# A change to a kernel

A Trainium2 kernel in raw Bass for eight cores. Each change is traced through the code before it is run; then its result is given, and at the end why.

## The inputs

From the reference program:

~~~python
kernel_name = 'mk_prb_d1_jaxref_4096_321ca8'
def setup_inputs(seed: int = 0):
    np.random.seed(seed)
    _w = jnp.asarray
    def _L0_attn_setup():
        import jax, jax.numpy as jnp
        import numpy as np
        H = 4096
        NH = 32
        QR = 1536
        KVR = 512
        RD = 64
        ND = 128
        VD = 128
        QK = RD + ND
        EPS = 1e-06
        THETA = 10000.0
        B, S = (2, 1024)
        def rmsnorm(x, w):
            norm = jnp.sqrt(jnp.sum(x * x, axis=-1, keepdims=True)) * x.shape[-1] ** (-0.5)
            return x / (norm + EPS) * w
        def rope_cos_sin(seq_len):
            inv_freq = 1.0 / THETA ** (jnp.arange(0, RD, 2, dtype=jnp.float32) / RD)
            t = jnp.arange(seq_len, dtype=jnp.float32)
            freqs = jnp.outer(t, inv_freq)
            emb = jnp.concatenate([freqs, freqs], -1)
            return (jnp.cos(emb), jnpp_cos_sin_dummy() if False else jnp.sin(emb))
        def rotate_half(x):
            x1, x2 = jnp.split(x, 2, axis=-1)
            return jnp.concatenate([-x2, x1], axis=-1)
        key = jax.random.key(seed)
        ks = jax.random.split(key, 8)
        sc = 0.02
        return {'hidden_states': jax.random.normal(ks[0], (B, S, H), jnp.float32), 'w_qa': jax.random.normal(ks[1], (H, QR), jnp.float32) * sc, 'g_qa': jnp.ones((QR,), jnp.float32), 'w_qb': jax.random.normal(ks[2], (QR, NH * QK), jnp.float32) * sc, 'w_kva': jax.random.normal(ks[3], (H, KVR + RD), jnp.float32) * sc, 'g_kva': jnp.ones((KVR,), jnp.float32), 'w_kvb': jax.random.normal(ks[4], (KVR, NH * (ND + VD)), jnp.float32) * sc, 'w_o': jax.random.normal(ks[5], (NH * VD, H), jnp.float32) * sc}
    _L0_attn_in = _L0_attn_setup()
    def _L0_ffn_setup():
        import jax, jax.numpy as jnp
        import numpy as np
        OUT, IN, RANK = (4096, 4096, 1024)
        B, T = (4, 4096)
        key = jax.random.key(seed)
        kx, ku, ks, kv = jax.random.split(key, 4)
        x = jax.random.normal(kx, (B, T, IN), dtype=jnp.float32)
        U = jax.random.normal(ku, (OUT, RANK), dtype=jnp.float32) / np.sqrt(OUT)
        S = jax.random.uniform(ks, (RANK,), dtype=jnp.float32, minval=0.1, maxval=10.0)
        S = jnp.sort(S)[::-1]
        V = jax.random.normal(kv, (IN, RANK), dtype=jnp.float32) / np.sqrt(IN)
        return {'x': x, 'U': U, 'S': S, 'V': V}
    _L0_ffn_in = _L0_ffn_setup()
    _d = {
        "L0_attn_hidden_states": _L0_attn_in["hidden_states"],
        "L0_attn_w_qa": _L0_attn_in["w_qa"],
        "L0_attn_g_qa": _L0_attn_in["g_qa"],
        "L0_attn_w_qb": _L0_attn_in["w_qb"],
        "L0_attn_w_kva": _L0_attn_in["w_kva"],
        "L0_attn_g_kva": _L0_attn_in["g_kva"],
        "L0_attn_w_kvb": _L0_attn_in["w_kvb"],
        "L0_attn_w_o": _L0_attn_in["w_o"],
        "L0_ffn_U": _L0_ffn_in["U"],
        "L0_ffn_S": _L0_ffn_in["S"],
        "L0_ffn_V": _L0_ffn_in["V"],
    }
    _x0 = _d["L0_attn_hidden_states"]
    _d["L0_attn_hidden_states"] = jax.random.normal(jax.random.fold_in(jax.random.key(seed), 1), (2, 4096, 4096), dtype=_x0.dtype)
    del _x0
    return _d
~~~

## The kernel

This version passes the check below. Parts that the changes do not touch are left out, as marked.

~~~python
import itertools
import math
import numpy as np
from contextlib import ExitStack
import concourse.bass as bass
import concourse.mybir as mybir
from concourse.bass_utils import run_bass_kernel_spmd
F32 = mybir.dt.float32
BF16 = mybir.dt.bfloat16
AF = mybir.ActivationFunctionType
ALU = mybir.AluOpType
AX = mybir.AxisListType
class Cfg:
    def __init__(self, D=4096, QR=1536, KVR=512, NH=32, RANK=1024,
# ... lines 15 to 20 left out
        self.QRC = QR // 128
# ... lines 22 to 33 left out
        self.SCALE = self.QK ** (-0.5)
        assert T_own % 512 == 0 and T_batch % 256 == 0
FULL = Cfg()
# ... lines 37 to 52 stand in the diff
        return 2 * p - 1 if k else 2 * p
    return p if name == "V" and k >= 4 else p + 1
def side_unit(p, i):
    for s in sorted(START):
        name, k = START[s]
        if s <= i < s + steps_of(name):
            who = owner(p, s)
            if 0 <= who < (2 * NPAIR if name == "l" else NPAIR):
                return name, who, 0 if name == "l" else k, i - s
    return None
def ends(p, i):
# ... lines 64 to 83 stand in the diff
        "kv_mm", "cs_mm", "ncs_done", "z_done", "mean_done", "sq_done", "add_done", "fold_done", "zsq_done",
        "zs_mm", "xs_mm", "rot_mm", "msq_done", "var_done", "chain", "d_done", "kc_done",
        "rcos_done", "rsin_done", "rsum_done", "kr_done", "krd_done",
        "qv_mm", "red_done", "csq_mm", "ncq_done", "q_ev", "qsq_done", "zq_mm", "qchain",
# ... lines 88 to 96 stand in the diff
    nc = bass.Bass("TRN2", target_bir_lowering=False)
    C = cfg
    def din(name, shape):
        return nc.dram_tensor(name, list(shape), F32, kind="ExternalInput").ap()
    NT, NO, DC, NH, KS = C.TSB, C.TSO, C.DC, C.NH, C.KS
    TO, TB = C.T_own, C.T_batch
    QRC, KVC, RC, NQC = C.QRC, C.KVC, C.RC, C.NQC
# ... lines 104 to 110 stand in the diff
    xo_in = din("xo", (TO, C.D))
    wkva_in = din("wkva", (128, DC * 640))
    wqv_in = din("wqv", (NW, 128, DC * 128))
    gs_in = din("gs", (128, QRC + KVC + RC))
    tab_in = din("tab", (NKN, 64, 1024))
    own_tab_in = din("own_tab", (128, 2 * TO))
    perm2_in = din("perm2d", (128, 128))
    wq_in = din("wq", (NPAIR, 128, QRC * 384))
# ... lines 119 to 124 left out
    with ExitStack() as top:
        E = top.enter_context
        S = {n: E(nc.semaphore(n)) for n in SEMS}
        BASE = 16512
        def at(off, name, cols, dt, parts=128):
            return nc.alloc_sbuf_tensor_at(name, [parts, cols], dt, offset=BASE + off)
        class Area:
            def __init__(self, off):
                self.off = off
            def put(self, name, cols, dt):
                t = at(self.off, name, cols, dt)
                self.off += -(-cols * (4 if dt is F32 else 2) // 32) * 32
                return t
# ... lines 138 to 140 left out
        ones_bf = a.put("ones_bf", 128, BF16)
# ... lines 142 to 152 left out
        A_MB, A_LV, A_T, A_COS, A_X, A_W = 83456, 87552, 91648, 100864, 104960, 170496
# ... lines 154 to 158 left out
        sin2 = at(A_COS + 2 * TO, "sin2", TO, BF16)
# ... lines 160 to 183 left out
        zs_ps = p1.enter_context(nc.psum_tensor("zsps", [128, 512], F32))
        xs_ps = p1.enter_context(nc.psum_tensor("xsps", [128, 512], F32))
# ... lines 186 to 195 left out
        qnope = [a.put(f"qnope{i}", 2048, BF16) for i in range(2)]
        qr = [a.put(f"qr{i}", 1024, BF16) for i in range(2)]
        qraw = a.put("qraw", 1024, BF16)
        qcos = a.put("qcos", 1024, BF16)
        qsin = a.put("qsin", 1024, BF16)
        sqt = [a.put(f"sqt{i}", 1024, BF16) for i in range(2)]
        qsq2 = a.put("qsq2", 1024, BF16)
        kfold = a.put("kfold", 1024, BF16)
        qfold = a.put("qfold", 1024, BF16)
        rfold = a.put("rfold", 512, BF16)
        A_TAIL = a.off
        PT = [a.put(f"PT{i}", 1024, BF16) for i in range(4)]
        acc = a.put("acc", 1024, F32)
        hl = a.put("hl", 2048, BF16)
        avraw = a.put("avraw", 1024, F32)
# ... lines 211 to 217 stand in the diff
        gbias = [gbuf[:, 10:11], gbuf[:, 11:12]]
        p3 = ExitStack()
        s_ps = p3.enter_context(nc.psum_tensor("sps", [128, 2048], F32))
        av_ps = p3.enter_context(nc.psum_tensor("avps", [128, 1024], F32))
# ... lines 222 to 226 left out
        assert A_X + 65536 + 8192 <= A_TAIL
# ... lines 228 to 230 left out
        out_ps = [p4.enter_context(nc.psum_tensor(f"outps{i}", [128, 512], F32)) for i in range(4)]
# ... lines 232 to 240 left out
            e.wait_ge(S[f"w_in{tile_slot(m)}"], 16 * ((m - 2) // 4 + 1 if m >= 2 else 1))
        def unit_bank(u):
            if u < HEAD and u % 3:
# ... lines 244 to 254 stand in the diff
            return max(4 * u, 2) if u < HEAD else 4 * u + 2
        def key_slot(p, g):
            return (NKN * p + g) % KSLOTS * 1024
        def unit_home(name, who, k):
            if name == "K":
                s = key_slot(who, k)
                return kring[:, s:s + 512], kring[:, s + 512:s + 1024]
            if name == "V":
                return vring[:, k * 1024:k * 1024 + 512], vring[:, k * 1024 + 512:(k + 1) * 1024]
            if name == "n":
                t = qnope[who % 2]
                return t[:, k * 512:k * 512 + 512], t[:, 1024 + k * 512:1536 + k * 512]
            return qraw[:, 0:512], qraw[:, 512:1024]
        def pool_program(e):
# ... lines 269 to 290 left out
            for m in range(NW):
                if 2 <= m < 6:
                    e.wait_ge(S["kv_mm"], 5 * NKN)
# ... lines 294 to 300 left out
            def load_wq(p):
                if p >= 1:
                    e.wait_ge(S["sd_mm"], all_of(UNIT["n", p - 1, 1]))
                e.dma_start(out=wq[:], in_=wq_in[p]).then_inc(S["wq_in"], 16)
            def load_wk(p):
                if p >= 1:
                    e.wait_ge(S["sd_mm"], all_of(UNIT["K", p - 1, NKN - 1]))
                e.dma_start(out=wk[:], in_=wk_in[p]).then_inc(S["wk_in"], 16)
            def load_wv(p):
                if p >= 1:
                    e.wait_ge(S["sd_mm"], all_of(UNIT["V", p - 1, NKN - 1]))
# ... lines 312 to 376 left out
        def vector_program(e):
# ... lines 378 to 490 left out
            def column_sums(m):
# ... lines 492 to 494 left out
                e.tensor_reduce(red[m % 2][:], ring[tile_slot(m)][:].rearrange("p (c m) -> p m c", c=DC),
                                axis=AX.X, op=ALU.add).then_inc(S["red_done"], 1)
# ... lines 497 to 508 left out
            for n in range(2 * QRC):
                if n == 4:
                    e.wait_ge(S["krs_mm"], 1)
                    e.reduce_max(krm, rot_ps[:], axis=AX.X).then_inc(S["krm_done"], 1)
# ... lines 513 to 522 left out
            for hf in range(2):
                e.wait_ge(S["qchain"], 4 * hf + 2)
                e.scalar_tensor_tensor(rqB[hf][:], vtmp[:] if hf else tA[:], C.EPS_RMS, rqB[hf][:],
                                       ALU.mult, ALU.add).then_inc(S["qd_done"], 1)
            for n in range(2 * QRC, 2 * NW):
# ... lines 528 to 530 left out
                if n == 2 * QRC:
                    e.wait_ge(S["zq_mm"], 2 * QRC)
# ... lines 533 to 536 left out
                e.scalar_tensor_tensor(vtmp[:], mB[hf][:], ncq[:, m:m + 1], kvt[n % 4],
                                       ALU.mult, ALU.add).then_inc(S["vt_done"], 1)
                e.wait_ge(S["vt_done"], n + 1 - 2 * QRC)
                lo = (m - QRC) * TO + hf * 512
                e.scalar_tensor_tensor(h1sT[:, lo:lo + 512], vtmp[:], Sv[:, m - QRC:m - QRC + 1],
                                       lnv[hf][:], ALU.mult, ALU.mult).then_inc(S["q_ev"], 1)
                if hf == 0 and m + 1 < NW:
                    column_sums(m + 1)
                if n == 2 * QRC:
                    e.wait_ge(S["qchain"], 8)
                k = 3 * (n - 2 * QRC)
                for i in range(k, min(k + 3, 2 * QRC)):
# ... lines 549 to 589 stand in the diff
                    e.wait_ge(S["km_done"], (NKN - 1) * p + g - 1)
                e.tensor_tensor(kfold[:], kfold[:], sqt[g % 2][:], ALU.max
                                ).then_inc(S["km_done"], 1)
            def normalize(n):
                e.wait_ge(S["r_done"], n + 1)
# ... lines 595 to 597 left out
                if n >= 2 and not last:
                    e.wait_ge(S[f"o_out{n % 2}"], 16 * (n // 2))
# ... lines 600 to 619 stand in the diff
                e.scalar_tensor_tensor(gmax, gprod[:, 0:1], 1e-18, gprod[:, 1:2], ALU.max, ALU.max
# ... lines 621 to 627 stand in the diff
                if J % 32 == 0:
                    return
                e.wait_ge(S["exp_done"], J + 1)
                done = next(sums)
                if J % 32 > 1:
                    e.wait_ge(S["acc_done"], done)
                elif J > 32:
                    e.wait_ge(S["hl_done"], J // 32 * 2)
                e.tensor_tensor(acc[:], PT[(J - 1) % 4][:] if J % 32 == 1 else acc[:], PT[J % 4][:],
                                ALU.add).then_inc(S["acc_done"], 1)
            def split_sums(n):
                e.wait_ge(S["acc_done"], 31 * (n + 1))
                if n >= 1:
                    e.wait_ge(S["sd_mm"], all_of(UNIT["l", n - 1, 0]))
                e.tensor_copy(hl[:, 0:1024], acc[:]).then_inc(S["hl_done"], 1)
                e.wait_ge(S["hl_done"], 2 * n + 1)
                e.tensor_tensor(hl[:, 1024:2048], acc[:], hl[:, 0:1024], ALU.subtract
                                ).then_inc(S["hl_done"], 1)
            def evict_values(n):
                e.wait_ge(S["av_mm"], 64 * (n + 1))
                if n >= 1:
# ... lines 649 to 669 stand in the diff
                for i in range(ITS):
# ... lines 671 to 710 stand in the diff
                e.wait_ge(S[f"xres_in{n % 4}"], 16 * (n // 4 + 1))
                if n >= 4:
                    e.wait_ge(S[f"out_q{n % 4}"], 16 * (n // 4))
                e.tensor_tensor(stage[n % 4][:], out_ps[n % 4][:], xres[n % 4][:], ALU.add
                                ).then_inc(S["out_ev"], 1)
        def scalar_program(e):
            e.wait_ge(S["memset_done"], len(const_vals) + 2)
            def squares(s, k):
# ... lines 719 to 721 left out
                elif s >= 1:
# ... lines 723 to 738 left out
            def chain_first(s):
                c = 7 * s
                e.wait_ge(S["var_done"], s + 1)
                e.activation(lnv[s % 2][:], tA[:], AF.Ln, bias=C.EPS_LN).then_inc(S["chain"], 1)
# ... lines 743 to 751 left out
            def chain_second(s):
# ... lines 753 to 755 left out
                e.activation(tB[:], tB[:], AF.Ln).then_inc(S["chain"], 1)
# ... lines 757 to 795 left out
            for n in range(2 * QRC):
# ... lines 797 to 801 left out
                else:
                    e.wait_ge(S["add_done"], 15 * NKN)
# ... lines 804 to 807 left out
            for hf in range(2):
                e.wait_ge(S["zq_mm"], 2 * QRC)
                if hf == 0:
                    e.wait_ge(S["kr_done"], NKN)
                e.activation(rqB[hf][:], (zs_ps, xs_ps)[hf][:], AF.Ln, scale=1.0 / C.QR, bias=1e-18
# ... lines 813 to 820 left out
                e.activation(rqB[hf][:], rqB[hf][:], AF.Ln).then_inc(S["qchain"], 1)
                e.wait_ge(S["qchain"], 4 * hf + 3)
                e.activation(rqB[hf][:], rqB[hf][:], AF.Exp, scale=-1.0).then_inc(S["qchain"], 1)
            for m in range(QRC + 1, NW):
# ... lines 825 to 836 stand in the diff
            def guard_root(p):
                e.wait_ge(S["gmax_done"], p + 1)
                e.activation(gln, gmax, AF.Ln).then_inc(S["gln_done"], 1)
                e.wait_ge(S["gln_done"], p + 1)
                e.activation(gexp, gln, AF.Exp, scale=0.5, bias=math.log(1.01 * C.SCALE)
                             ).then_inc(S["gexp_done"], 1)
            def evict_values(n):
                e.wait_ge(S["av_mm"], 64 * (n + 1))
                if n >= 1:
                    e.wait_ge(S["o_done"], n)
                e.activation(avraw[:, 0:512], av_ps[:, 0:512], AF.Identity
                             ).then_inc(S["avx_ev"], 1)
# ... lines 849 to 861 stand in the diff
                    e.wait_ge(S["km_done"], (NKN - 1) * p)
                elif g >= 3:
                    e.wait_ge(S["km_done"], (NKN - 1) * p + g - 2)
# ... lines 865 to 874 stand in the diff
            for p in range(NPAIR):
# ... lines 876 to 895 stand in the diff
                        e.wait_ge(S["gb_done"], p + 1)
                    if I >= 4:
                        J = I - 4
                        e.wait_ge(S["av_mm"], 2 * (J + 1))
                        e.wait_ge(S["acc_done"], 31 * (J // 32) + max(J % 32, 1))
# ... lines 901 to 906 stand in the diff
            e.wait_ge(S["memset_done"], len(const_vals) + 2)
            for c in range(DC):
# ... lines 909 to 911 left out
                for i in (4, 0, 1, 2, 3):
                    w = w_kva[:, c * 640 + i * 128:c * 640 + i * 128 + 128]
                    m1 = e.matmul(xs_ps[:, i:i + 1], w, ones_bf[:, 0:1], start=(c == 0 and i == 4),
                                  stop=(c == DC - 1), skip_group_check=True)
                    mm = e.matmul(kvt[i], w, xb[0][:, c * 512:(c + 1) * 512], start=(c == 0),
                                  stop=(c == DC - 1))
                    if c == DC - 1:
                        mm.then_inc(S["kv_mm"], 1)
            m1.then_inc(S["cs_mm"], 1)
            def token_sums(s):
# ... lines 922 to 924 left out
                for i in range(KVC):
                    mm = e.matmul(zs_ps[:], ones_bf[:], zsqt[:, i * 512:(i + 1) * 512],
                                  start=(i == 0), stop=(i == KVC - 1))
                mm.then_inc(S["zs_mm"], 1)
# ... lines 929 to 941 left out
            for s in range(1, NKN):
                for i in (4, 0, 1, 2, 3):
# ... lines 944 to 946 left out
                    for c in range(DC):
                        if i == 4 and c % 8 == 0:
                            wait_x(e, s, c)
                        mm = e.matmul(kvt[i], w_kva[:, c * 640 + i * 128:c * 640 + i * 128 + 128],
                                      xb[s % 2][:, c * 512:(c + 1) * 512], start=(c == 0),
                                      stop=(c == DC - 1))
                    mm.then_inc(S["kv_mm"], 1)
                    if i == 4:
                        token_sums(s - 1)
            def query_sums(n):
                e.wait_ge(S["qsq_done"], n + 1)
                if n < 2:
                    e.wait_ge(S["chain" if n == 0 else "var_done"], 7 * NKN if n == 0 else NKN)
                e.matmul((zs_ps, xs_ps)[n % 2][:], ones_bf[:], qsqt[n % 4][:], start=(n < 2),
                         stop=(n >= 2 * QRC - 2), skip_group_check=True).then_inc(S["zq_mm"], 1)
            for n in range(2 * NW):
# ... lines 963 to 969 left out
                for c in range(DC):
                    mm = e.matmul(kvt[n % 4], ring[tile_slot(m)][:, c * 128:(c + 1) * 128],
# ... lines 972 to 974 left out
                if hf == 1:
# ... lines 976 to 981 left out
                    e.matmul(kvt[4][:, m:m + 1], red[m % 2][:], ones_f32[:, 0:1], start=True, stop=True,
                             skip_group_check=True).then_inc(S["csq_mm"], 1)
# ... lines 984 to 987 left out
                if n == 3:
                    e.wait_ge(S["krx_done"], NKN - 1)
                    e.wait_ge(S["rsin_done"], NKN)
                    e.matmul(rot_ps[:], ones_bf[64:128, :], rt[0][64:128, :], start=True, stop=True
                             ).then_inc(S["krs_mm"], 1)
            def rows(to0, to1, w0, x0, w1, x1, start, stop):
                m0 = e.matmul(to0, w0[0:64, :], x0[0:64, :], start=start, stop=stop,
                              skip_group_check=True)
                m1 = e.matmul(to1, w1[64:128, :], x1[64:128, :], start=start, stop=stop,
                              skip_group_check=True)
                return m0, m1
            def open_unit(u, depth):
                if u >= depth:
                    wait_unit_empty(e, u - depth)
            def close_part(u, part, mm):
                mm[0].then_inc(S["sd_mm"], 1)
                mm[1].then_inc(S["sd_mm"], 1)
            def swap_wait(u):
                e.wait_ge(S["sd_mm"], half_of(u))
            def key_part(p, g, part):
                u = UNIT["K", p, g]
                bank = unit_bank(u)
                X, Y = (bank[:, 0:512], bank[:, 512:1024])[::1 - 2 * part]
                if part:
                    swap_wait(u)
# ... lines 1013 to 1016 left out
                for c in range(KVC):
                    w = [wk[:, c * 256 + h * 128:c * 256 + h * 128 + 128] for h in range(2)]
                    tok = k_cnT[:, c * TB + g * 512:c * TB + g * 512 + 512]
                    mm = rows(X, Y, w[part], tok, w[1 - part], tok, c == 0 and not part,
                              c == KVC - 1 and part == 1)
                close_part(u, part, mm)
            def value_part(p, g, part):
                u = UNIT["V", p, g]
                bank = unit_bank(u)
                X, Y = (bank[:, 0:512], bank[:, 512:1024])[::1 - 2 * part]
                if part:
                    swap_wait(u)
                else:
                    open_unit(u, 3 if u < HEAD else 1)
                    if g == 0:
                        e.wait_ge(S["wv_in"], 16 * (p + 1))
                for t in range(2):
                    for c in range(KVC):
# ... lines 1035 to 1037 left out
                        mm = rows(X[:, t * 256:(t + 1) * 256], Y[:, t * 256:(t + 1) * 256],
                                  tok[part], w, tok[1 - part], w, t == 0 and c == 0 and not part,
                                  t == 1 and c == KVC - 1 and part == 1)
                close_part(u, part, mm)
# ... lines 1042 to 1062 stand in the diff
                bank = unit_bank(u)
                X, Y = (bank[:, 0:512], bank[:, 512:1024])[::1 - 2 * part]
                if part:
                    swap_wait(u)
                else:
                    open_unit(u, 3 if u < HEAD else 1)
                    wait_unit_empty(e, UNIT["rope", p, 0])
                tok = [qraw[:, b * 512:b * 512 + 512] for b in range(2)]
                close_part(u, part, rows(X, Y, perm2, tok[part], perm2, tok[1 - part],
                                         not part, part == 1))
            def sums_part(n, part):
                u = UNIT["l", n, 0]
                bank = unit_bank(u)
                X, Y = (bank[:, 0:512], bank[:, 512:1024])[::1 - 2 * part]
                if part:
                    swap_wait(u)
                else:
                    open_unit(u, 1)
                    e.wait_ge(S["hl_done"], 2 * n + 2)
                for k in range(2):
                    r = [hl[:, k * 1024 + h * 512:k * 1024 + h * 512 + 512] for h in range(2)]
# ... lines 1084 to 1116 stand in the diff
                    wait_unit_empty(e, HEAD - 2)
                    wait_unit_empty(e, HEAD - 1)
                    e.wait_ge(S["krd_done"], NKN)
                if I >= 2:
                    e.wait_ge(S["exp_done"], I - 1)
                half = i // 32
# ... lines 1123 to 1125 left out
                q = [qnope[p % 2][:, half * 1024 + h * 512:half * 1024 + h * 512 + 512] for h in range(2)]
                rk_ = kr2[:, kt * 128:(kt + 1) * 128]
                rq_ = qr[p % 2][:, half * 512:half * 512 + 512]
                rows(b[:, 0:512], b[:, 512:1024], k[0], q[0], k[1], q[1], True, False)
                mm = rows(b[:, 0:512], b[:, 512:1024], rk_, rq_, rk_, rq_, False, False)
                mm[0].then_inc(S["sc_first"], 1)
                mm[1].then_inc(S["sc_first"], 1)
            def scores_second(I):
                p, i, kt = I // ITS, I % ITS, I % 32
                half = i // 32
# ... lines 1136 to 1140 left out
                mm = rows(b[:, 512:1024], b[:, 0:512], k[1], q[1], k[0], q[0], False, True)
                mm[0].then_inc(S["s_mm"], 1)
                mm[1].then_inc(S["s_mm"], 1)
            def values_first(J):
                p, kt = J // ITS, J % 32
                if p == NPAIR - 1 and J % ITS < 32 and kt % 4 == 0 and kt >= 16:
                    wait_unit_empty(e, UNIT["V", p, kt // 4])
# ... lines 1148 to 1158 left out
                mm = rows(av_ps[:, 0:512], av_ps[:, 512:1024], v[0], r[0], v[1], r[1],
                          kt == 0, False)
                mm[0].then_inc(S["a1_done"], 1)
                mm[1].then_inc(S["a1_done"], 1)
            def values_second(J):
# ... lines 1164 to 1167 left out
                mm = rows(av_ps[:, 512:1024], av_ps[:, 0:512], v[1], r[1], v[0], r[0],
                          False, kt == 31)
                mm[0].then_inc(S["av_mm"], 1)
                mm[1].then_inc(S["av_mm"], 1)
            def side_part(name, who, k, part):
                if name == "K":
                    key_part(who, k, part)
                elif name == "V":
                    value_part(who, k, part)
                elif name == "perm":
# ... lines 1178 to 1189 stand in the diff
                if unit and unit[0] in ("rope", "n"):
                    query_piece(*unit)
                elif unit:
                    side_part(*unit)
            e.wait_ge(S["qnorm_done"], 2 * QRC)
            e.wait_ge(S["qchain"], 8)
            e.wait_ge(S["krm_done"], 1)
            for n, (name, k) in enumerate(HEAD_START):
                if n == 1:
                    e.wait_ge(S["q_ev"], 2 * NW - 2)
                elif n == 2:
# ... lines 1201 to 1220 left out
            def head_products(n, lo, hi):
                j, t = n // NO, n % NO
                for c in range(lo, hi):
                    mm = e.matmul(out_ps[n % 4][:], oT[t // 4][:, c * 512 + t % 4 * 128:
                                                               c * 512 + t % 4 * 128 + 128],
                                  wo[j % 2][:, c * 512:(c + 1) * 512], start=False, stop=(c == NH - 1))
                if hi == NH:
                    mm.then_inc(S["out_mm"], 1)
# ... lines 1229 to 1268 left out
def make_perm():
    perm = np.zeros((64, 64), dtype=np.float32)
# ... lines 1271 to 1277 left out
def make_in_map(cfg, weights, x_full, r):
# ... lines 1279 to 1282 left out
    NB, TO = cfg.T_batch // 512, cfg.T_own
# ... lines 1284 to 1293 left out
def kernel(L0_attn_hidden_states, L0_attn_w_qa, L0_attn_g_qa, L0_attn_w_qb,
# ... lines 1295 to 1300 left out
    qb = np.concatenate([qb[..., 0, :128], qb[..., 1, :128], qb[..., 0, 128:], qb[..., 1, 128:]],
                        axis=-1).transpose(2, 1, 0, 3)
# ... lines 1303 to 1333 left out
~~~

## The check

Each version is built for the chip and then run in the instruction-level simulator with its race detector on. The run must end, and the outputs must be finite and agree with the reference within bounds. A version can fail by a data race, a semaphore race, a deadlock, NaN or inf, wrong values, a read of memory that it has not written, or a refusal by the build. The simulator fills memory that was never written with NaN and refuses most reads of bytes that still belong to an earlier tile.

## Change 1, to the kernel above

~~~diff
--- before.py
+++ after.py
@@ -37,16 +37,15 @@
 NPAIR = 16
 ITS = 64
 SEQ = (2, 3, 4, 5, 6, 7, 0, 1)
-START = {0: ("rope", 0), 6: ("l", 1), 8: ("perm", 0), 10: ("V", 4), 12: ("V", 5), 14: ("K", 0),
+START = {0: ("rope", 0), 6: ("l", 1), 8: ("V", 4), 10: ("perm", 0), 12: ("V", 5), 14: ("K", 0),
          16: ("V", 6), 18: ("K", 1), 20: ("V", 7), 22: ("K", 2), 24: ("K", 3), 26: ("n", 0),
-         32: ("n", 1), 38: ("l", 0), 40: ("K", 4), 42: ("V", 0), 44: ("K", 5), 46: ("V", 1),
-         48: ("K", 6), 50: ("K", 7), 52: ("V", 2), 54: ("gq", 0), 56: ("gk", 0), 58: ("V", 3)}
-WIDE = ("perm", "l", "gq", "gk")
+         34: ("n", 1), 42: ("l", 0), 44: ("V", 0), 46: ("K", 4), 48: ("V", 1), 50: ("K", 5),
+         52: ("V", 2), 54: ("K", 6), 56: ("K", 7), 58: ("V", 3), 60: ("g", 0)}
 HEAD_START = (("rope", 0), ("n", 0), ("n", 1), ("perm", 0), ("K", 0), ("V", 0), ("K", 1), ("V", 1),
-              ("K", 2), ("K", 3), ("K", 4), ("K", 5), ("K", 6), ("K", 7), ("gq", 0), ("V", 2),
-              ("gk", 0), ("V", 3))
+              ("K", 2), ("K", 3), ("K", 4), ("K", 5), ("K", 6), ("K", 7), ("V", 2), ("g", 0), ("V", 3))
+STEPS = {"rope": 6, "n": 8}
 def steps_of(name):
-    return 6 if name in ("rope", "n") else 2
+    return STEPS.get(name, 2)
 def owner(p, s):
     name, k = START[s]
     if name == "l":
@@ -64,20 +63,14 @@
     unit = side_unit(p, i) if i >= 0 else None
     return unit[:3] if unit and unit[3] == steps_of(unit[0]) - 1 else None
 def unit_table():
-    number, narrow, wide = {}, [], []
-    def add(name, who, k):
-        number[name, who, k] = len(narrow)
-        narrow.append((narrow[-1] if narrow else 0) + (name not in WIDE))
-        wide.append((wide[-1] if wide else 0) + (name in WIDE))
-    for name, k in HEAD_START:
-        add(name, 0, k)
+    order = [(name, 0, k) for name, k in HEAD_START]
     for p in range(NPAIR):
         for i in range(ITS):
             unit = side_unit(p, i)
             if unit and unit[3] == 0:
-                add(*unit[:3])
-    add("l", 2 * NPAIR - 1, 0)
-    return number, narrow, wide
+                order.append(unit[:3])
+    order.append(("l", 2 * NPAIR - 1, 0))
+    return {unit: n for n, unit in enumerate(order)}
 SEMS = ("memset_done", "const_in", "perm_in", "gs_in", "tab_in",
         *(f"x0_in{k}" for k in range(8)), *(f"wa_in{k}" for k in range(8)),
         *(f"x_in{b}_{k}" for b in range(2) for k in range(4)), *(f"w_in{k}" for k in range(6)),
@@ -88,9 +81,9 @@
         "qd_done", "rstd_done", "qnorm_done", "vt_done",
         "wq_in", "wk_in", "wv_in", "krq_done", "krx_done", "krs_mm", "krm_done",
         "sc_first", "s_mm", "exp_done", "a1_done", "av_mm", "avx_ev", "avy_ev", "acc_done",
-        "hl_done", "sd_mm", "x_free", "y_free", "w_free", "qc_done", "qrot_done", "pq_done",
+        "hl_done", "sd_mm", "x_free", "y_free", "qf_done", "kf_done", "rf_done", "rq_done", "qc_done", "qrot_done", "pq_done",
         "pk_done", "km_done", "qm_done", "rm_done", "ps_done", "gprod_done", "gmax_done",
-        "gln_done", "gexp_done", "gb_done", "r_done", "ln_done", "o_done", "o_out0", "o_out1",
+        "gln_done", "gexp_done", "gb_done", "r_done", "ln_done", "qs_done", "o_done", "o_out0", "o_out1",
         "wo_in0", "wo_in1", "u_in0", "u_in1", "oT0_in", "oT1_in", "xres_in0", "xres_in1",
         "xres_in2", "xres_in3", "out_mm", "out_ev", "out_q0", "out_q1", "out_q2", "out_q3")
 def build_program(cfg: Cfg):
@@ -104,7 +97,7 @@
     NKN = TB // 512
     KVR, RD = C.KVR, C.RD
     NSTEP = NPAIR * ITS
-    UNIT, NARROW, WIDES = unit_table()
+    UNIT = unit_table()
     HEAD = len(HEAD_START)
     NW = QRC + RC
     xt_in = din("xt", (NKN, 128, DC * 512))
@@ -211,7 +204,10 @@
         recip = a.put("recip", 1024, F32)
         oTt = [a.put(f"oTt{i}", 1024, BF16) for i in range(2)]
         gbuf = a.put("gbuf", 16, F32)
-        assert a.off <= 212832
+        qf = a.put("qf", 512, BF16)
+        kf = a.put("kf", 512, BF16)
+        gqs = a.put("gqs", 512, F32)
+        assert a.off <= 212832, a.off
         rq, rk, gprod = gbuf[:, 0:2], gbuf[:, 2:4], gbuf[:, 4:6]
         gmax, gln, gexp = (gbuf[:, n:n + 1] for n in (6, 7, 8))
         krm = ncs[:, 5:6]
@@ -244,11 +240,8 @@
                 return s_ps[:, (u % 3 - 1) * 1024:(u % 3) * 1024]
             return sd_ps[:]
         def wait_unit_empty(e, u):
-            if u and WIDES[u] > WIDES[u - 1]:
-                e.wait_ge(S["w_free"], WIDES[u])
-            else:
-                e.wait_ge(S["x_free"], NARROW[u])
-                e.wait_ge(S["y_free"], NARROW[u])
+            e.wait_ge(S["x_free"], u + 1)
+            e.wait_ge(S["y_free"], u + 1)
         def all_of(u):
             return 4 * u + 6 if u < HEAD - 1 else 4 * u + 4
         def half_of(u):
@@ -549,41 +542,75 @@
                     query_norm(i)
             def evict_second(name, who, k):
                 u = UNIT[name, who, k]
+                bank = unit_bank(u)[:, 512:1024]
                 e.wait_ge(S["sd_mm"], all_of(u))
-                e.tensor_copy(unit_home(name, who, k)[1], unit_bank(u)[:, 512:1024]
-                              ).then_inc(S["y_free"], 1)
+                if name == "l":
+                    if who >= 1:
+                        e.wait_ge(S["o_done"], who)
+                    e.tensor_copy(recip[:, 512:1024], bank).then_inc(S["y_free"], 1)
+                elif name == "perm":
+                    if who == 0:
+                        e.wait_ge(S["const_in"], 32)
+                    else:
+                        e.wait_ge(S["qrot_done"], who)
+                    e.tensor_tensor(qsin[:, 512:1024], bank, sin2[:, 512:1024], ALU.mult
+                                    ).then_inc(S["y_free"], 1)
+                elif name == "g":
+                    e.reduce_max(rk, bank.rearrange("p (h n) -> p h n", h=2), axis=AX.X
+                                 ).then_inc(S["y_free"], 1)
+                else:
+                    e.tensor_copy(unit_home(name, who, k)[1], bank).then_inc(S["y_free"], 1)
             def query_cos(p):
                 wait_unit_empty(e, UNIT["rope", p, 0])
                 if p == 0:
                     e.wait_ge(S["const_in"], 32)
                 e.tensor_tensor(qcos[:], qraw[:], cos2[:], ALU.mult).then_inc(S["qc_done"], 1)
             def query_rotate(p):
-                u = UNIT["perm", p, 0]
-                e.wait_ge(S["sd_mm"], all_of(u))
-                e.tensor_tensor(qsin[:], unit_bank(u), sin2[:], ALU.mult
-                                ).then_inc(S["w_free"], 1)
+                wait_unit_empty(e, UNIT["perm", p, 0])
+                e.tensor_tensor(qsin[:, 0:512], qsin[:, 0:512], sin2[:, 0:512], ALU.mult
+                                ).then_inc(S["qs_done"], 1)
                 e.wait_ge(S["qc_done"], p + 1)
-                e.wait_ge(S["w_free"], WIDES[u])
+                e.wait_ge(S["qs_done"], p + 1)
                 e.tensor_tensor(qr[p % 2][:], qcos[:], qsin[:], ALU.add
                                 ).then_inc(S["qrot_done"], 1)
             def rope_max(p):
                 e.wait_ge(S["ps_done"], p + 1)
                 if p >= 1:
-                    e.wait_ge(S["sd_mm"], all_of(UNIT["gq", p - 1, 0]))
+                    e.wait_ge(S["sd_mm"], all_of(UNIT["g", p - 1, 0]))
                 e.tensor_tensor(rfold[:], qsq2[:, 0:512], qsq2[:, 512:1024], ALU.max
                                 ).then_inc(S["rm_done"], 1)
-            def query_max(p):
-                t = qnope[p % 2]
-                wait_unit_empty(e, UNIT["n", p, 1])
+                e.wait_ge(S["rm_done"], p + 1)
+                e.tensor_tensor(rfold[:, 0:256], rfold[:, 0:256], rfold[:, 256:512], ALU.max
+                                ).then_inc(S["rf_done"], 1)
+            def query_squares(p, h):
+                wait_unit_empty(e, UNIT["n", p, h])
+                if h:
+                    e.wait_ge(S["qm_done"], 2 * p + 1)
+                else:
+                    e.wait_ge(S["rm_done"], p + 1)
+                t = qnope[p % 2][:].rearrange("q (b h n) -> q b h n", b=2, h=2)[:, :, h, :]
+                e.tensor_tensor(qsq2[:].rearrange("q (b n) -> q b n", b=2), t, t, ALU.mult
+                                ).then_inc(S["pq_done"], 1)
+            def query_max(p, h):
+                e.wait_ge(S["pq_done"], 2 * p + h + 1)
+                if p >= 1 and h == 0:
+                    e.wait_ge(S["qf_done"], p)
+                e.tensor_tensor(qfold[:, h * 512:h * 512 + 512], qsq2[:, 0:512], qsq2[:, 512:1024],
+                                ALU.max).then_inc(S["qm_done"], 1)
+            def halves(t, b):
+                return t[:].rearrange("q (h b n) -> q h b n", h=2, b=2)[:, :, b, :]
+            def query_fold(p):
+                e.wait_ge(S["qm_done"], 2 * p + 2)
                 if p >= 1:
-                    e.wait_ge(S["sd_mm"], all_of(UNIT["gq", p - 1, 0]))
-                e.wait_ge(S["rm_done"], p + 1)
-                e.tensor_tensor(qfold[:], t[:, 0:1024], t[:, 0:1024], ALU.mult
-                                ).then_inc(S["pq_done"], 1)
-                e.tensor_tensor(qsq2[:], t[:, 1024:2048], t[:, 1024:2048], ALU.mult
-                                ).then_inc(S["pq_done"], 1)
-                e.wait_ge(S["pq_done"], 2 * (p + 1))
-                e.tensor_tensor(qfold[:], qfold[:], qsq2[:], ALU.max).then_inc(S["qm_done"], 1)
+                    e.wait_ge(S["sd_mm"], all_of(UNIT["g", p - 1, 0]))
+                e.tensor_tensor(qf[:].rearrange("q (h n) -> q h n", h=2), halves(qfold, 0),
+                                halves(qfold, 1), ALU.max).then_inc(S["qf_done"], 1)
+            def key_fold(p):
+                e.wait_ge(S["km_done"], (NKN - 1) * (p + 1))
+                if p >= 1:
+                    e.wait_ge(S["sd_mm"], all_of(UNIT["g", p - 1, 0]))
+                e.tensor_tensor(kf[:].rearrange("q (h n) -> q h n", h=2), halves(kfold, 0),
+                                halves(kfold, 1), ALU.max).then_inc(S["kf_done"], 1)
             def key_max(p, g):
                 e.wait_ge(S["pk_done"], NKN * p + g + 1)
                 if g > 1:
@@ -600,20 +627,12 @@
                 to = oT[n % 2][:, (NPAIR - 1) * 1024:] if last else oTt[n % 2][:]
                 e.tensor_tensor(to, avraw[:], recip[:], ALU.mult
                                 ).then_inc(S["o_done"], 1)
-            def longest(name, p, to):
-                u = UNIT[name, p, 0]
-                e.wait_ge(S["sd_mm"], all_of(u))
-                e.reduce_max(to, unit_bank(u).rearrange("p (h n) -> p h n", h=2), axis=AX.X
-                             ).then_inc(S["w_free"], 1)
-            def evict_sums(n):
-                u = UNIT["l", n, 0]
-                e.wait_ge(S["sd_mm"], all_of(u))
-                if n >= 1:
-                    e.wait_ge(S["o_done"], n)
-                e.tensor_copy(recip[:], unit_bank(u)).then_inc(S["w_free"], 1)
             def guard_product(p):
+                wait_unit_empty(e, UNIT["g", p, 0])
+                e.reduce_max(rq, gqs[:].rearrange("p (h n) -> p h n", h=2), axis=AX.X
+                             ).then_inc(S["rq_done"], 1)
                 e.wait_ge(S["krm_done"], 1)
-                e.wait_ge(S["w_free"], WIDES[UNIT["gk", p, 0]])
+                e.wait_ge(S["rq_done"], p + 1)
                 e.scalar_tensor_tensor(gprod, rk, krm, rq, ALU.add, ALU.mult
                                        ).then_inc(S["gprod_done"], 1)
                 e.wait_ge(S["gprod_done"], p + 1)
@@ -621,7 +640,7 @@
                                        ).then_inc(S["gmax_done"], 1)
             def guard_bias(p):
                 e.wait_ge(S["gexp_done"], p + 1)
-                e.tensor_scalar(gbias[p % 2], gexp, -1.0, 30.0, ALU.mult, ALU.add
+                e.tensor_scalar(gbias[p % 2], gexp, -1.0, 60.0, ALU.mult, ALU.add
                                 ).then_inc(S["gb_done"], 1)
             sums = itertools.count(0)
             def add_step(J):
@@ -649,21 +668,22 @@
                     e.wait_ge(S["o_done"], n)
                 e.tensor_copy(avraw[:, 512:1024], av_ps[:, 512:1024]).then_inc(S["avy_ev"], 1)
             for name, k in HEAD_START:
-                if name not in WIDE:
-                    evict_second(name, 0, k)
-                    if name == "rope":
-                        query_cos(0)
-                    elif name == "K" and k:
-                        key_max(0, k)
-                    elif name == "V" and k == 1:
-                        rope_max(0)
-                        query_max(0)
+                evict_second(name, 0, k)
+                if name == "rope":
+                    query_cos(0)
                 elif name == "perm":
                     query_rotate(0)
-                elif name == "gq":
-                    longest("gq", 0, rq)
-                elif name == "gk":
-                    longest("gk", 0, rk)
+                elif name == "K" and k:
+                    key_max(0, k)
+                    if k == NKN - 1:
+                        key_fold(0)
+                elif name == "V" and k == 1:
+                    rope_max(0)
+                    for h in range(2):
+                        query_squares(0, h)
+                        query_max(0, h)
+                    query_fold(0)
+                elif name == "g":
                     guard_product(0)
             guard_bias(0)
             for p in range(NPAIR):
@@ -671,40 +691,41 @@
                     I = p * ITS + i
                     if I >= 2:
                         add_step(I - 2)
+                    if i == 0 and p >= 1:
+                        guard_bias(p)
                     if I % 32 == 2 and I >= 32:
                         evict_values(I // 32 - 1)
                         split_sums(I // 32 - 1)
                     done = ends(p, i)
-                    if done and done[0] not in WIDE:
+                    if done:
                         evict_second(*done)
                         if done[0] == "rope":
                             query_cos(p + 1)
-                    elif done and done[0] == "l":
-                        evict_sums(done[1])
-                    elif done and done[0] == "perm":
-                        query_rotate(p + 1)
-                    elif done and done[0] == "gq":
-                        longest("gq", p + 1, rq)
-                    elif done and done[0] == "gk":
-                        longest("gk", p + 1, rk)
-                        guard_product(p + 1)
                     if p + 1 < NPAIR:
-                        if i == 15:
+                        if i == 12:
+                            query_rotate(p + 1)
+                        elif i == 16:
                             rope_max(p + 1)
-                        elif i == 39:
-                            query_max(p + 1)
-                        elif i == 61:
-                            guard_bias(p + 1)
+                        elif i in (37, 44):
+                            query_squares(p + 1, i // 44)
+                        elif i in (39, 46):
+                            query_max(p + 1, i // 46)
+                        elif i == 50:
+                            query_fold(p + 1)
+                        elif i == 62:
+                            guard_product(p + 1)
                     before = ends(p, i - 2)
                     if before and before[0] == "K" and before[2]:
                         key_max(p + 1, before[2])
-                    if i == 14 and p >= 1 or i == 46:
+                        if before[2] == NKN - 1:
+                            key_fold(p + 1)
+                    if i == 14 and p >= 1 or i == 48:
                         normalize(2 * p - 1 if i == 14 else 2 * p)
             add_step(NSTEP - 2)
             add_step(NSTEP - 1)
             evict_values(2 * NPAIR - 1)
             split_sums(2 * NPAIR - 1)
-            evict_sums(2 * NPAIR - 1)
+            evict_second("l", 2 * NPAIR - 1, 0)
             normalize(2 * NPAIR - 1)
             for n in range(C.NJ * NO):
                 e.wait_ge(S["out_mm"], n + 1)
@@ -825,12 +846,26 @@
                 column_sums(m)
             def evict_first(name, who, k):
                 u = UNIT[name, who, k]
+                bank = unit_bank(u)[:, 0:512]
                 e.wait_ge(S["sd_mm"], all_of(u))
-                e.activation(unit_home(name, who, k)[0], unit_bank(u)[:, 0:512], AF.Identity
-                             ).then_inc(S["x_free"], 1)
+                if name == "l":
+                    if who >= 1:
+                        e.wait_ge(S["o_done"], who)
+                    e.activation(recip[:, 0:512], bank, AF.Ln).then_inc(S["x_free"], 1)
+                elif name == "perm":
+                    if who >= 1:
+                        e.wait_ge(S["qrot_done"], who)
+                    e.activation(qsin[:, 0:512], bank, AF.Identity).then_inc(S["x_free"], 1)
+                elif name == "g":
+                    if who >= 1:
+                        e.wait_ge(S["rq_done"], who)
+                    e.activation(gqs[:], bank, AF.Identity).then_inc(S["x_free"], 1)
+                else:
+                    e.activation(unit_home(name, who, k)[0], bank, AF.Identity
+                                 ).then_inc(S["x_free"], 1)
             def log_sums(n):
-                e.wait_ge(S["w_free"], WIDES[UNIT["l", n, 0]])
-                e.activation(recip[:], recip[:], AF.Ln).then_inc(S["ln_done"], 1)
+                wait_unit_empty(e, UNIT["l", n, 0])
+                e.activation(recip[:, 512:1024], recip[:, 512:1024], AF.Ln).then_inc(S["ln_done"], 1)
             def reciprocal_sums(n):
                 e.wait_ge(S["ln_done"], n + 1)
                 e.activation(recip[:], recip[:], AF.Exp, scale=-1.0).then_inc(S["r_done"], 1)
@@ -849,13 +884,13 @@
             def rope_squares(p):
                 e.wait_ge(S["qrot_done"], p + 1)
                 if p >= 1:
-                    e.wait_ge(S["qm_done"], p)
+                    e.wait_ge(S["qm_done"], 2 * p)
                 e.activation(qsq2[:], qr[p % 2][:], AF.Square).then_inc(S["ps_done"], 1)
             def key_squares(p, g):
                 s = key_slot(p, g)
                 wait_unit_empty(e, UNIT["K", p, g])
                 if g == 0 and p >= 1:
-                    e.wait_ge(S["sd_mm"], all_of(UNIT["gk", p - 1, 0]))
+                    e.wait_ge(S["kf_done"], p)
                 elif g == 0:
                     e.wait_ge(S["krm_done"], 1)
                 elif g < 3 and p >= 1:
@@ -865,10 +900,9 @@
                 e.activation((sqt[g % 2] if g else kfold)[:], kring[:, s:s + 1024], AF.Square
                              ).then_inc(S["pk_done"], 1)
             for name, k in HEAD_START:
-                if name not in WIDE:
-                    evict_first(name, 0, k)
-                    if name == "K":
-                        key_squares(0, k)
+                evict_first(name, 0, k)
+                if name == "K":
+                    key_squares(0, k)
                 elif name == "perm":
                     rope_squares(0)
             guard_root(0)
@@ -876,20 +910,20 @@
                 for i in range(ITS):
                     I = p * ITS + i
                     done = ends(p, i)
-                    if done and done[0] not in WIDE:
+                    if done:
                         evict_first(*done)
                     before = ends(p, i - 1)
                     if before and before[0] == "K":
                         key_squares(p + 1, before[2])
                     if I % 32 == 2 and I >= 32:
                         evict_values(I // 32 - 1)
-                    if i == 10 and p >= 1 or i == 40:
-                        log_sums(2 * p - 1 if i == 10 else 2 * p)
-                    elif i == 12 and p >= 1 or i == 44:
-                        reciprocal_sums(2 * p - 1 if i == 12 else 2 * p)
+                    if i == 8 and p >= 1 or i == 44:
+                        log_sums(2 * p - 1 if i == 8 else 2 * p)
+                    elif i == 10 and p >= 1 or i == 46:
+                        reciprocal_sums(2 * p - 1 if i == 10 else 2 * p)
                     elif i == 14 and p + 1 < NPAIR:
                         rope_squares(p + 1)
-                    elif i == 60 and p + 1 < NPAIR:
+                    elif i == 63 and p + 1 < NPAIR:
                         guard_root(p + 1)
                     e.wait_ge(S["s_mm"], 2 * (I + 1))
                     if i == 0:
@@ -901,6 +935,7 @@
                     e.activation(PT[I % 4][:], s_ps[:, I % 2 * 1024:(I % 2 + 1) * 1024], AF.Exp,
                                  scale=C.SCALE, bias=gbias[p % 2]).then_inc(S["exp_done"], 1)
             evict_values(2 * NPAIR - 1)
+            evict_first("l", 2 * NPAIR - 1, 0)
             log_sums(2 * NPAIR - 1)
             reciprocal_sums(2 * NPAIR - 1)
         def tensor_program(e):
@@ -1042,21 +1077,23 @@
             def query_piece(name, p, h, piece):
                 u = UNIT[name, p, h]
                 bank = unit_bank(u)
-                part = piece // 3
+                half = steps_of(name) // 2
+                part = piece // half
                 X, Y = (bank[:, 0:512], bank[:, 512:1024])[::1 - 2 * part]
                 if piece == 0:
                     open_unit(u, 3 if u < HEAD else 1)
                     if name == "rope":
                         e.wait_ge(S["wq_in"], 16 * (p + 1))
-                elif piece == 3:
+                elif piece == half:
                     swap_wait(u)
-                for c in range(piece % 3 * 4, piece % 3 * 4 + 4):
+                per = QRC // half
+                for c in range(piece % half * per, piece % half * per + per):
                     lo = c * 384 + (256 if name == "rope" else h * 128)
                     w = wq[:, lo:lo + 128]
                     tok = [q_cnT[:, c * TO + b * 512:c * TO + b * 512 + 512] for b in range(2)]
                     mm = rows(X, Y, w, tok[part], w, tok[1 - part], c == 0 and not part,
                               c == QRC - 1 and part == 1)
-                if piece % 3 == 2:
+                if piece % half == half - 1:
                     close_part(u, part, mm)
             def perm_part(p, part):
                 u = UNIT["perm", p, 0]
@@ -1084,33 +1121,24 @@
                     mm = rows(X, Y, ones_bf, r[part], ones_bf, r[1 - part], k == 0 and not part,
                               k == 1 and part == 1)
                 close_part(u, part, mm)
-            def guard_query_part(p, part):
-                u = UNIT["gq", p, 0]
+            def guard_part(p, part):
+                u = UNIT["g", p, 0]
                 bank = unit_bank(u)
-                X, Y = (bank[:, 0:512], bank[:, 512:1024])[::1 - 2 * part]
-                r = [qfold[:, h * 512:h * 512 + 512] for h in range(2)]
+                X, Y = bank[:, 0:512], bank[:, 512:1024]
                 if part:
                     swap_wait(u)
-                    mm = rows(X, Y, ones_bf, r[1], ones_bf, r[0], False, True)
+                    m0, m1 = rows(Y, X, ones_bf, kf, ones_bf, qf, False, False)
+                    m1 = e.matmul(X[:, 256:512], ones_bf[64:128, :], rfold[64:128, 0:256], start=False,
+                                  stop=True, skip_group_check=True)
                 else:
                     open_unit(u, 3 if u < HEAD else 1)
-                    e.wait_ge(S["qm_done"], p + 1)
-                    e.wait_ge(S["rm_done"], p + 1)
-                    rows(X, Y, ones_bf, r[0], ones_bf, r[1], True, False)
-                    mm = rows(X, Y, ones_bf, rfold, ones_bf, rfold, False, False)
-                close_part(u, part, mm)
-            def guard_key_part(p, part):
-                u = UNIT["gk", p, 0]
-                bank = unit_bank(u)
-                X, Y = (bank[:, 0:512], bank[:, 512:1024])[::1 - 2 * part]
-                r = [kfold[:, h * 512:h * 512 + 512] for h in range(2)]
-                if part:
-                    swap_wait(u)
-                else:
-                    open_unit(u, 3 if u < HEAD else 1)
-                    e.wait_ge(S["km_done"], (NKN - 1) * (p + 1))
-                close_part(u, part, rows(X, Y, ones_bf, r[part], ones_bf, r[1 - part],
-                                         not part, part == 1))
+                    e.wait_ge(S["qf_done"], p + 1)
+                    e.wait_ge(S["rf_done"], p + 1)
+                    e.wait_ge(S["kf_done"], p + 1)
+                    m0, m1 = rows(X, Y, ones_bf, qf, ones_bf, kf, True, False)
+                    m0 = e.matmul(X[:, 0:256], ones_bf[0:64, :], rfold[0:64, 0:256], start=False,
+                                  stop=False, skip_group_check=True)
+                close_part(u, part, (m0, m1))
             def scores_first(I):
                 p, i, kt = I // ITS, I % ITS, I % 32
                 if I == 0:
@@ -1178,12 +1206,11 @@
                     perm_part(who, part)
                 elif name == "l":
                     sums_part(who, part)
-                elif name == "gq":
-                    guard_query_part(who, part)
-                elif name == "gk":
-                    guard_key_part(who, part)
-                else:
-                    for piece in range(3 * part, 3 * part + 3):
+                elif name == "g":
+                    guard_part(who, part)
+                else:
+                    half = steps_of(name) // 2
+                    for piece in range(half * part, half * part + half):
                         query_piece(name, who, k, piece)
             def side(p, i):
                 unit = side_unit(p, i)
~~~

### Trace

1. Hunks in order.
 - START/HEAD_START: "gq" and "gk" merge into "g" at 60; perm moves to 10 and V4 to 8; "n" takes 8 steps; l0 moves to 42. HEAD is now 17.
 - `unit_table`: plain numbering; NARROW, WIDES and `w_free` go.
 - SEMS: adds qf_done, kf_done, rf_done, rq_done and qs_done.
 - SBUF: adds qf and kf (512 BF16 each) and gqs (512 F32).
 - `wait_unit_empty`: `x_free` and `y_free` at u+1.
 - Vector: second-bank eviction for every kind, split query squares, two new folds, guard product from gqs and rk, bias 60.
 - Scalar: first-bank eviction for every kind; log of one half of recip; new step numbers.
 - TensorE: pieces by `steps_of`; `guard_part` replaces the two guard units.

2. Counters. Does each unit give exactly one `x_free` and one `y_free`, in unit order? All four branches of `evict_first` end in `x_free`, all four of `evict_second` in `y_free`. Head loops walk HEAD_START; main loops call both on every `done`; the last "l" (31) is evicted after the loop on both engines. Spans do not overlap: rope 0-5, l 6-7, V4 8-9, perm 10-11, V5 12-13, K0 14-15, ... n0 26-33, n1 34-41, l 42-43, V0 44-45, ... K7 56-57, V3 58-59, g 60-61. Count u+1 is exact.

3. sd_mm with HEAD=17. u=15: `all_of` = 66; u=16: 68; u=17: half 70, all 72. The head loop body is left out; the constants imply part 0 of the next unit precedes part 1 of the current one, giving 17+16=33 parts = 66 after u=15. This agrees. Banks: u=14 has s_ps slot 1, u=15 sd_ps, u=16 slot 0. `scores_first(0)` waits for units 15 and 16, so counts reach 17 and slot 1 is covered as well. Unit 17 opens sd_ps after count 17.

4. Head deadlock? g (u=15) part 0 waits for `kf_done` 1 before V2's part 1 is issued. Does the fold need V2? Vector evicts K7, runs `key_max(0,7)` and `key_fold(0)`, and only then V2. K7's part 1 follows V2's part 0, ahead of g. Scalar's `key_squares(0,7)` precedes its V2 eviction. `qf_done` and `rf_done` come at V1. No cycle.

5. Query pieces. n: half=4, per=12//4=3; piece 0 covers c 0-2, piece 3 c 9-11 and closes; piece 4 swaps; piece 7 reaches c=11 with stop. rope: half=3, per=4, as before. `side_part` issues half*part up to half*part+half. All 12 chunks run in each part.

6. SBUF space. Growth is 1024+1024+2048 = 4096 against `a.off <= 212832`. After A_TAIL: PT 8192, acc, hl, avraw, recip and oTt at 4096 each, gbuf 64, new 4096: total 32832, so A_TAIL must not exceed 180000. The printed assert demands A_TAIL ≥ 104960+73728 = 178688. From qnope to rfold is 29696 bytes; vring looks like 16384. KSLOTS is left out, but the old K4..K7 times (40, 44, 48, 50) fit 12 slots, 24576 bytes. From A_X that makes 175616 plus whatever else sits there; wk and wv (2048 each) would give 179712 and an end of 212544, under by 288. The area's start is unseen, so this stays likely rather than proved.

7. guard_part, PSUM. Part 0: X gets qf rows 0-63 (start), Y gets kf rows 64-127 (start), X[:,0:256] gets rfold rows 0-63. Part 1 after `swap_wait`: Y gets kf rows 0-63, X gets qf rows 64-127, X[:,256:512] gets rfold rows 64-127. Do two row tiles meet in one bank? In each part X sees one row tile and Y the other; the increments sit on the last matmul of each, so the swap wait covers both. The Trainium skill's PSUM page says `first_mm` clears only the bank it writes, so X's and Y's starts do not disturb each other. Y never gets stop=True; that page measures `last_mm` as having no effect, and these calls carry `skip_group_check`. The closing unit in sd_ps is "l", which stops both banks.

8. Layout. qnope columns are b*1024+h*512+n, matching "(b h n)". qfold is h*512+token; `halves` keeps h and halves the tokens; qf is h*256+n. rfold rows 0-63 are head 0, which lands in X columns 0-255; head 1 lands in 256-511. kf is alike. `reduce_max` with h=2 gives [128,2] for rk and rq. An elementwise maximum over more tokens still bounds the norms from above.

9. Is bias 60 safe? Scores cannot exceed the bound, so exp ≤ e^60, about 1e26, and a shift cancels in the normalisation. Underflow likely recedes, since the offset rises by 30, though the bound is looser. Likely finite either way.

10. New buffers.
 - qf, kf and rfold: writers wait for `sd_mm` of g(p-1); the reader waits for all three done counts.
 - kfold: `key_squares(p,0)` waits for `kf_done` p, after the fold's read.
 - qfold: `query_max(p,0)` waits for `qf_done` p.
 - qsq2: rope squares wait for `qm_done` 2p; `query_squares(p,0)` for rm_done p+1, h=1 for qm_done 2p+1; each `query_max` for its pq_done.
 - gqs: Scalar waits for `rq_done` who; Vector reads after x_free.
 - rk: written on Vector after the previous product's `gprod_done` wait.

11. perm. Scalar writes qsin[:,0:512], Vector qsin[:,512:1024]; both wait for `qrot_done` who. `query_rotate` at step 12 waits for both counters, then qs_done before the add. const_in 32 is waited for by Vector. Scalar and Vector read separate 2 KiB banks, so no collision.

12. recip. Scalar logs half 0 from PSUM, Vector copies half 1, each after `o_done` who. `log_sums` waits for both counters before its in-place Ln; the Exp waits ln_done. Steps: l1 evicted 7, log 8, Exp 10, normalize 14; l0 43, 44, 46, 48. Tail: normalize(30) runs at step 48 of pair 15, so `o_done` 31 is met.

13. Steady deadlock. PE step 60 waits for `key_fold`, Vector step 59, which needs Scalar's squares at step 58, ahead of exp(58). g ends at 61; product at Vector 62; root at Scalar 63; `guard_bias` at Vector step 0 after exp of step 62; Scalar's i==0 exp waits for gb_done. Every dependence goes backwards. For p=15 `guard_product` and `guard_root` are skipped, and V4-V7 have the explicit waits in `values_first`.

14. Rings. K4-K7 and V0-V3 come no earlier than before, so no old reader is newly overtaken. V4 moves from 10 to 8; its previous readers are J=48-51 of the last pair, issued earlier on PE than V4's part, and eviction waits for that part's sd_mm. The next unit's open proves V4 filled before J=16.

15. Weighing. No certain fault is met. The riskiest new access is kfold and the new kf around `key_fold`, closed by `e.wait_ge(S["kf_done"], p)` in `key_squares` and by the `sd_mm` wait on g(p-1). What remains is the unseen start of the SBUF area and any hidden use of removed names, either a build refusal. The forecast is a pass.

Verdict before the run: it passes the check (chance of passing: 83 in 100).

### Result

The version passed the check. It also gave the right result on a Trainium2 chip.

## Why change 1 passed

A near version deadlocked:

~~~text
DeadlockException: Deadlock detected!
simulate(): machine quiescent with 5 timeline(s) still parked — deadlock:
  Core 0: PE waits for DVE, DVE waits for PE.
  Core 0: PE is stuck at I-17026 (EventSemaphore, just before kernel.py:1029): kf_done (Sem189) is 0 and must be >= 1. DVE I-1718 (TensorTensor, kernel.py:612) would add 1, but comes 3 instructions after I-1715, where DVE is stuck; 15 more instructions would add to it.
  Core 0: DVE is stuck at I-1715 (EventSemaphore, just before kernel.py:562): sd_mm (Sem185) is 58 and must be >= 62. PE I-17028 (Matmult, kernel.py:1031) would add 1, but comes 2 instructions after I-17026, where PE is stuck; 1413 more instructions would add to it.
[cut]
~~~

From that version to this one:

~~~diff
--- before.py
+++ after.py
@@ -676,4 +676,6 @@
                 elif name == "K" and k:
                     key_max(0, k)
+                    if k == NKN - 1:
+                        key_fold(0)
                 elif name == "V" and k == 1:
                     rope_max(0)
@@ -682,6 +684,4 @@
                         query_max(0, h)
                     query_fold(0)
-                elif name == "V" and k == 2:
-                    key_fold(0)
                 elif name == "g":
                     guard_product(0)
~~~

In the head, `HEAD_START` puts `("V", 2)` at unit 14, `("g", 0)` at 15 and `("V", 3)` at 16. `all_of` gives 58 for K7 (unit 13) and 62 for V2. A value of 58 is 29 parts: part 0 of units 0 to 14 and part 1 of units 0 to 13. So PE runs g's part 0 before V2's part 1, an order the constants imply, since the head loop's body is left out.

`guard_part` part 0 waits `e.wait_ge(S["kf_done"], p + 1)`. The only producer is `key_fold`, on DVE. It must therefore come before DVE's wait for V2. The passing code calls it under `if k == NKN - 1:`, right after `key_max(0, k)`; that needs nothing beyond K7.

The near version called it under `elif name == "V" and k == 2:`, after `evict_second`. Its message shows the cycle: DVE waits for `sd_mm` at 62 with 58 present, and the `kf_done` increment, I-1718, stands 3 instructions behind. PE waits for `kf_done` with 0 present. The rule comes from code and message: a wait must not sit ahead, on its own queue, of work its producer needs.

The trace in hindsight. The forecast was right. Step 4 decided it: it names `kf_done` 1 waited for "before V2's part 1 is issued" and closes it with `key_fold(0)` called before V2, the very order the near version lacks: it has the call, but after V2's eviction. Step 3's 66, 68, 70 and 72 recount correctly. Step 15 ranks the kfold access as riskiest, but the head order closed in step 4 is what the near run broke. Step 6 rested on guesses for the left-out buffers, and step 3 inferred the left-out head loop. The result settles the space and removed-name doubts: the build accepted the kernel.

To carry over. When two units are merged and parts of neighbouring units interleave on PE, check that each new producer on the evicting engine is issued before that engine waits for a unit whose second part follows the consumer.
